# A change to a kernel

A Trainium2 kernel in raw Bass. Each change is traced through the code before it is run; then its result is given, and at the end why.

## The inputs

From the reference program:

~~~python
kernel_name = 'mk_xattn_seq_d1_seqx_r4_8c71c4'
~~~

The reference program's inputs, by name, type and shape:

~~~text
x: float32 [4, 512, 256]
ctx_1024: float32 [4, 1024, 256]
L0_xattn_sa_wq: float32 [256, 256]
L0_xattn_sa_bq: float32 [256]
L0_xattn_sa_wk: float32 [256, 256]
L0_xattn_sa_bk: float32 [256]
L0_xattn_sa_wv: float32 [256, 256]
L0_xattn_sa_bv: float32 [256]
L0_xattn_sa_wo: float32 [256, 256]
L0_xattn_sa_bo: float32 [256]
L0_xattn_ca_wq: float32 [256, 256]
L0_xattn_ca_bq: float32 [256]
L0_xattn_ca_wk: float32 [256, 256]
L0_xattn_ca_bk: float32 [256]
L0_xattn_ca_wv: float32 [256, 256]
L0_xattn_ca_bv: float32 [256]
L0_xattn_ca_wo: float32 [256, 256]
L0_xattn_ca_bo: float32 [256]
L0_xattn_ln1_g: float32 [256]
L0_xattn_ln1_b: float32 [256]
L0_xattn_ln2_g: float32 [256]
L0_xattn_ln2_b: float32 [256]
L0_xattn_ln3_g: float32 [256]
L0_xattn_ln3_b: float32 [256]
L0_xattn_router_w: float32 [256, 8]
L0_xattn_router_b: float32 [8]
L0_xattn_e_w1: float32 [8, 256, 1024]
L0_xattn_e_b1: float32 [8, 1024]
L0_xattn_e_w2: float32 [8, 1024, 256]
L0_xattn_e_b2: float32 [8, 256]
~~~

## The kernel

This version passes the check below. Parts that the changes do not touch are left out, as marked.

~~~python
import concourse.bass as bass
from concourse import mybir
from contextlib import ExitStack
F32 = mybir.dt.float32
BF16 = mybir.dt.bfloat16
I32 = mybir.dt.int32
U32 = mybir.dt.uint32
ACT = mybir.ActivationFunctionType
ALU = mybir.AluOpType
X = mybir.AxisListType.X
P = 128
B, S, SE, D = 4, 512, 1024, 256
H, HD = 16, 16
E, FF = 8, 1024
DC, FC = D // P, FF // P
QT, ET = S // P, SE // P
# ... lines 17 to 23 left out
SCALE = HD ** -0.5
PARTS = 3
# ... lines 26 to 28 left out
KR = NG * HD
# ... lines 30 to 36 left out
LAST_BATCH = TT - QT
EARLY = 2
EARLY_TILES = 4
EARLY_LEAST = 2
ROWS_LAND = 5300
CHOICE, PLACING = 2 * QT + 4, 9
def chosen(b):
    return b * (CHOICE + PLACING) + CHOICE + (b == B - 1)
UNIT_LIST = [(b, 0, u) for b in range(2) for u in range(UNITS)]
for _b in range(B):
    for _u in range(UNITS):
        UNIT_LIST.append((_b, 1, _u))
# ... lines 49 to 54 stand in the diff
    return [((0, 1, 2, 3), 0, P), ((0, 1, 2, 3), 1, 2 * P)] + [((j, j + 1), q, (q + 1) * P) for q in (2, 3) for j in (0, 2)]
def score_groups(kind, kt):
    wide = 1 if kind or kt < 2 else 2 if kt == 2 else 4
    return [tuple(range(j, j + wide)) for j in range(0, G, wide)]
def key_tiles(kind):
    return ET if kind else QT
def closing_unit(b, s):
    if s < 4:
        return b, 0, 2 * (s % 2) + 1
    return b, 1, 2 * ((s - 4) // 2 if s < 8 else s - 8) + 1
class Planner:
# ... lines 66 to 97 left out
    def build(self):
        main, maxima = [], []
        for n, (b, kind, u) in enumerate(UNIT_LIST):
            for kt in range(key_tiles(kind)):
                groups = score_groups(kind, kt)
                for i, js in enumerate(groups):
                    main.append(("score", n, kt, js, i == len(groups) - 1))
            for js, q, keys in max_groups(kind):
                maxima.append(("max", n, js, q, keys))
            maxima.append(("max_rows", n))
        weighs = [("weigh", n, kt) for n, (b, kind, u) in enumerate(UNIT_LIST) for kt in range(key_tiles(kind))]
        turns = [("o_turn", n) for n in range(len(UNIT_LIST))]
        a_chain, k_chain, v_chain, s_chain, c_chain = [], [], [], [], []
        for b in range(B):
            a_chain += [("split", b, s) for s in (0, 2, 1, 3)] + [("values", b, 0, p) for p in range(QT // 2)]
            if b + 1 < B:
                a_chain.append(("load_x", b + 1))
            k_chain += [("split", b, s) for s in (4, 5, 6, 7)]
            v_chain += [("values", b, 1, p) for p in range(ET // 2)]
            if b + 1 < B:
                v_chain.append(("load_ctx", b + 1))
            s_chain += [("att_turn", b, 0), ("out", b, 0), ("stats", b, 0), ("norm", b, 0), ("norm_turn", b, 0), ("split", b, 8), ("split", b, 9)]
            c_chain += [("att_turn", b, 1), ("out", b, 1), ("stats", b, 1), ("norm", b, 1), ("norm_turn", b, 1), ("route", b)]
            if b < B - 1:
                c_chain += [("choose", b), ("place", b)]
        self.tracks = {"weigh": weighs, "turn": turns, "main": main, "max": maxima, "a": a_chain, "k": k_chain, "v": v_chain, "s": s_chain,
                       "c": c_chain}
        self.at_head = {k: 0 for k in self.tracks}
        self.todo_sp = []
        self.max_ahead = self.main_behind = 0.0
        self.unit_cost = {0: 4200.0, 1: 14000.0}
        self.begin()
        while any(self.at_head[k] < len(t) for k, t in self.tracks.items()):
            self.step()
        self.flush_sp(float("inf"))
# ... lines 133 to 141 stand in the diff
            if ev[0] == "weigh" and rows:
                spread.append(rows.pop(0))
        assert not rows
        self.order = spread
        for step, behind in ((("pads",), ("choose", B - 2)), (("first_row",), ("att_turn", B - 1, 1)), (("experts", 0), ("norm", B - 1, 1)), (("experts", 1), ("route", B - 1)),
                             (("rank",), ("experts", 1)), (("experts", 2), ("rank",))):
            self.order.insert(self.order.index(behind) + 1, step)
        return self.order
    def begin(self):
        for ev in (("load_x", 0), ("load_ctx", 0), ("load_res", 0), ("constants",), ("more_constants",)):
            self.order.append(ev)
# ... lines 153 to 156 left out
    def needs(self, ev):
        k, d = ev[0], self.done
        if k == "split":
# ... lines 160 to 176 left out
        if k == "load_x":
            b = ev[1]
            return max(d["values", b - 1, 0, 1], d["split", b - 1, 3]) if ("values", b - 1, 0, 1) in d else None
        if k == "load_ctx":
            b = ev[1]
            return max(d["values", b - 1, 1, 3], d["split", b - 1, 7]) if ("split", b - 1, 7) in d else None
        if k == "max":
# ... lines 184 to 186 left out
            if js[0] == 0 and q == 0:
# ... lines 188 to 191 left out
                if n >= 2 and ("parts", n - 2) not in d:
                    return None
            return ready
        if k == "max_rows":
# ... lines 196 to 198 left out
            return max(d["parts", n] + self.HOP, self.v_slots[0] + self.HOP)
        if k == "score":
            n, kt, js, last = ev[1:]
            if ("rows_in", n) not in d:
# ... lines 203 to 205 left out
            return max(d["rows_in", n] if kt == 0 and js[0] == 0 else 0.0, self.a_slots[0] + self.HOP)
# ... lines 207 to 251 left out
    def place(self, ev, ready):
        k, d = ev[0], self.done
        self.order.append(ev)
        if k == "split":
# ... lines 256 to 268 left out
        elif k in ("load_x", "load_ctx"):
            d[ev] = max(ready, self.free["pool"]) + (9000 if k == "load_x" else 12000)
            self.use("pool", ready, 800)
        elif k == "max":
# ... lines 273 to 281 left out
            if (js, q, keys) == max_groups(kind)[-1]:
                self.order.append(("max_parts", n))
                d["parts", n] = self.use("pool", self.free["dve"] + self.HOP, 1100)
        elif k == "max_rows":
            n = ev[1]
            self.v_job(60, 220, ready)
            self.todo_sp.append((self.v_slots[-1] + self.HOP + 200, ("rows_in", n)))
        elif k == "score":
# ... lines 290 to 295 left out
            if last:
                d["exp", n, kt] = self.a_slots[-1]
                if kind == 0:
                    self.order.append(("mask", n, kt))
# ... lines 300 to 303 left out
        elif k == "weigh":
# ... lines 305 to 309 left out
            tile = sum(key_tiles(x[1]) for x in UNIT_LIST[:n]) + kt
            self.probs[tile % 2] = end
            if (b, kind, u, kt) == (B - 1, 0, UNITS - 1, QT - 1):
                self.order.append(("experts_in",))
            if kt == key_tiles(kind) - 1:
                self.order.append(("o_out", n))
# ... lines 316 to 320 left out
        elif k in ("att_turn", "norm_turn"):
# ... lines 322 to 329 left out
        elif k == "stats":
# ... lines 331 to 333 left out
            if ev[2] == 0:
                b = ev[1]
                if b + 1 < B:
                    self.order.append(("load_res", b + 1))
                    d["load_res", b + 1] = self.free["pool"] + 6000
        elif k == "norm":
# ... lines 340 to 343 left out
            if ev[2] == 0 and ev[1] + 1 < B:
                self.order.append(("add_bias", ev[1] + 1))
# ... lines 346 to 355 left out
        if k == "split" and ev[2] == 9:
            self.held["o_t"] = None
    def flush_sp(self, now):
        left = []
        for ready, ev in sorted(self.todo_sp, key=lambda x: x[0]):
# ... lines 361 to 364 left out
            if guard is None or max(ready, guard) > now:
                left.append((ready, ev))
                continue
            self.order.append(ev)
            self.done[ev] = self.use("sp", max(ready, guard), 700) + ROWS_LAND
        self.todo_sp = left
    def step(self):
# ... lines 372 to 374 left out
        for name, track in self.tracks.items():
            i = self.at_head[name]
            if i < len(track):
                ready = self.needs(track[i])
                if ready is not None:
                    heads.append((name, track[i], ready))
        if not heads:
            times = [max(r, 0.0) for r, _ in self.todo_sp]
# ... lines 383 to 385 left out
        first = min(max(r, now) for _, _, r in heads)
        near = [h for h in heads if max(h[2], now) <= first + self.SOON]
        name, ev, ready = min(near, key=self.rank)
# ... lines 389 to 393 left out
        at = m[i][1] if i < len(m) else len(UNIT_LIST)
# ... lines 395 to 397 left out
        name, ev, ready = head
        now = self.free["pe"]
        act, dve = self.free["act"] - now, self.free["dve"] - now
        if name == "weigh":
            return 0
        if name in ("turn",):
            return 1
        if ev[0] in ("stats", "norm", "max_rows", "load_x", "load_ctx", "choose", "place"):
            return 0.5
        if name == "max":
            return 3 + dve / 1e4 - (2.5 if self.lead() < self.LEAD[0] else 0) + (2 if self.lead() > self.LEAD[1] else 0)
        if name == "main":
            return 3 + act / 1e4
        return 2 if min(act, dve) > 600 else 5
# ... lines 412 to 417 stand in the diff
            k = ev[0]
            if k in ("max", "max_rows", "o_turn", "out", "route", "place"):
                self.v[ev] = v
                v += 1
            elif k in ("split", "values", "score"):
                self.a[ev] = a
                a += 1
            elif k in ("att_turn", "norm_turn"):
                self.a[ev] = a
# ... lines 427 to 432 stand in the diff
                self.tile[ev[1:3]] = len(self.tile)
            elif k == "stats":
                self.ln[ev[1:]] = len(self.ln)
            elif k == "mask":
                self.masks[ev[1:]] = len(self.masks)
        assert self.pv == self.tile
        assert [ev[1] for ev in ORDER if ev[0] == "max_rows"] == [ev[1] for ev in ORDER if ev[0] == "o_out"] == list(range(len(UNIT_LIST)))
    def last_pv(self, b, kind, u):
        return self.pv[UNIT_NO[b, kind, u], key_tiles(kind) - 1]
    def last_max(self, n):
        js, q, keys = max_groups(UNIT_LIST[n][1])[-1]
        return self.v["max", n, js, q, keys]
NO = Numbers()
SPLIT_AT = [ev[1:] for ev in ORDER if ev[0] == "split"]
def decoder_layer(nc, a, out):
    ctx = ExitStack()
    with ctx:
        def sb(name, shape, dt=F32):
            return ctx.enter_context(nc.sbuf_tensor(name, shape, dt))
        def sem(name):
            return ctx.enter_context(nc.semaphore(name))
# ... lines 454 to 470 left out
        ln_gb = sb("ln_gb", [P, 6, D])
# ... lines 472 to 475 left out
        router_b = sb("router_b", [P, E])
# ... lines 477 to 481 left out
        const_in = sem("const_in")
        cross_in = sem("cross_in")
        const_made = sem("const_made")
        const_cast = sem("const_cast")
        w_in = [sem("w_in0"), sem("w_in1")]
        route = sem("route")
        rank_full = sem("rank_full")
        slots_ready = sem("slots_ready")
        scattered = sem("scattered")
        xt_in, ctx_in, x_in = sem("xt_in"), sem("ctx_in"), sem("x_in")
        v_full, v_free = sem("v_full"), sem("v_free")
        a_full, a_free = sem("a_full"), sem("a_free")
# ... lines 494 to 499 stand in the diff
        maxp_ready = sem("maxp_ready")
        max_in = [sem(f"max_in{i}") for i in range(AHEAD_ROWS)]
        pv_done = sem("pv_done")
        o_out = sem("o_out")
        recip_done = sem("recip_done")
        stats_done, mean_ready, eps_added, rstd_ready = sem("stats_done"), sem("mean_ready"), sem("eps_added"), sem("rstd_ready")
        y_ready = sem("y_ready")
        bias_added = sem("bias_added")
        centred, scaled = sem("centred"), sem("scaled")
        kept = sem("kept")
        passed = sem("passed")
        last_wo = sb("w_ca_wo", [P, DC, D])
        router_w = sb("w_router", [P, DC, E])
# ... lines 513 to 530 left out
        b1 = sb("b1", [P, E * FC])
        gelu_warm = sb("gelu_warm", [P, 1])
        att_ctx = ExitStack()
        def sba(name, shape, dt=F32):
            return att_ctx.enter_context(nc.sbuf_tensor(name, shape, dt))
        w = {n: sba("w_" + n, [P, DC, D]) for n in ("sa_wq", "sa_wk", "sa_wv", "sa_wo", "ca_wq", "ca_wk", "ca_wv")}
        w["ca_wo"] = last_wo
        out_b = sba("out_b", [P, 2, D])
        mask_q = sba("mask_q", [P, P], BF16)
        parts = [sba(f"parts{i}", [P, PARTS, S], BF16) for i in range(2)]
        rest = [sba(f"rest{i}", [P, S]) for i in range(2)]
        self_stacks = [t[:, :, :].rearrange("p o n -> p (o n)").bitcast(BF16).rearrange("p (h t) -> p h t", h=H) for t in big]
        q_stack = [self_stacks[0], sba("q_stack_cross", [P, H, S], BF16)]
        k_stack = [self_stacks[1], sba("k_stack_cross", [P, H, SE], BF16)]
        v_ext = [sba("v_self", [P, QT, H, 2 * HD]), sba("v_cross", [P, ET, H, 2 * HD])]
        probs = [sba(f"probs{i}", [P, G, S]) for i in range(2)]
        o_sb = [sba(f"o_sb{i}", [P, S]) for i in range(2)]
        y = [y_self, y_cross]
        max_q = [sba(f"max_q{i}", [P, G * QT]) for i in range(2)]
        max_r = sba("max_r", [P, G * QT])
        max_p = [sba(f"max_p{i}", [P, PARTS, G * QT], BF16) for i in range(2)]
        max_t = [sba(f"max_t{i}", [PARTS * G * QT, P], BF16) for i in range(2)]
        recip = sba("recip", [P, QT, G])
# ... lines 554 to 566 stand in the diff
            if s < 2:
                return "sa_wq", xt, "sa_bq", s, 0
            if s < 4:
                return "sa_wk", xt, "sa_bk", s - 2, 0
            if s < 8:
                return "ca_wk", ctxt, "ca_bk", (s - 4) // 2, S * (s % 2)
            return "ca_wq", o_t, "ca_bq", s - 8, 0
        def load_weights(sp, e, i):
            sp.dma_start(w1[i][:, :, :], a["e_w1"][bass.ds(e, 1)].rearrange("o (c p) n -> p (o c) n", p=P)).then_inc(w_in[i], 16)
            sp.dma_start(w2[i][:, :, :], a["e_w2"][bass.ds(e, 1)].rearrange("o (c p) n -> p (o c) n", p=P)).then_inc(w_in[i], 16)
        ONE_PAIR = float.fromhex("0x1.007f000000000p+0")
        def ones_rows(stack):
            return stack[KR:KM, :, :].rearrange("p h t -> p (h t)").bitcast(F32)
        class Routing:
            def __init__(self, space, t0, t1):
# ... lines 582 to 586 left out
                self.segment, self.total = (self.take(n * E).rearrange("p (e t) -> p e t", e=E) for _ in range(2))
# ... lines 588 to 596 left out
            def choose(self, step):
# ... lines 598 to 601 left out
                step(vec.tensor_tensor(self.one_hot, self.idx_f.unsqueeze(3).to_broadcast([P, 2, n, E]),
                                       expert_no[:, :].unsqueeze(1).unsqueeze(1).to_broadcast([P, 2, n, E]), ALU.is_equal))
# ... lines 604 to 609 left out
            def place(self, step, bank):
# ... lines 611 to 615 left out
                step(vec.tensor_tensor(self.slot, self.running, self.total, ALU.subtract))
                step(vec.tensor_tensor(self.slot, self.slot, within, ALU.add))
                step(vec.tensor_tensor(self.slot, self.slot, expert_end[:, :].unsqueeze(2).to_broadcast([P, E, n]), ALU.add))
                step(vec.tensor_tensor(self.picked, self.one_hot, self.slot.rearrange("p e t -> p t e").unsqueeze(1).to_broadcast([P, 2, n, E]),
                                       ALU.mult),
                     vec.tensor_tensor(expert_end[:, :], expert_end[:, :], self.running[:, :, n - 1], ALU.add))
                step(vec.reduce_sum(self.slot_f, self.picked, X))
                vec.tensor_copy(x2_all[:, self.t0:self.t0 + n, D + 1], self.idx_f[:, 0, :]).then_inc(slots_ready, 1)
                return vec.tensor_copy(self.slot_i, self.slot_f)
        batch_rows = [Routing(route_space, b * QT, (b + 1) * QT) for b in range(B)]
        def route_at(b):
# ... lines 627 to 632 stand in the diff
            with nc.allow_non_contiguous_dma(reason="two columns of 256 numbers"):
                for n in ("sa_bq", "sa_bk"):
                    sp.dma_start(bias[n][:, :], a[n].rearrange("(c p) -> p c", p=P)).then_inc(bias_in, 16)
            sp.dma_start(w["sa_wv"][:, :, :], a["sa_wv"].rearrange("(c p) n -> p c n", p=P)).then_inc(wv_in, 16)
            for n in ("ca_wk", "ca_wv"):
                sp.dma_start(w[n][:, :, :], a[n].rearrange("(c p) n -> p c n", p=P)).then_inc(cross_in, 16)
            with nc.allow_non_contiguous_dma(reason="four columns of 256 numbers"):
                for n in ("ca_bk", "sa_bv", "ca_bq", "ca_bv"):
                    sp.dma_start(bias[n][:, :], a[n].rearrange("(c p) -> p c", p=P)).then_inc(more_bias_in, 16)
            for ev in ORDER:
                k = ev[0]
# ... lines 644 to 649 stand in the diff
                        sp.wait_ge(pv_done, NO.last_pv(*before) + 1)
                    for part in range(PARTS):
# ... lines 652 to 673 stand in the diff
                    if b:
                        sp.wait_ge(pv_done, NO.last_pv(b - 1, kind, u) + 1)
                    sp.wait_ge(v_free, NO.v["max_rows", n] + 1)
                    sp.dma_start(q_stack[kind][KR:KM, G * u:G * (u + 1), :].rearrange("p h t -> p (h t)").rearrange("p (c t) -> p c t", t=P),
                                 max_t[n % 2][:, :]).then_inc(max_in[n % AHEAD_ROWS], 16)
                elif k == "experts_in":
                    sp.wait_ge(pv_done, NO.last_pv(B - 1, 0, UNITS - 1) + 1)
                    for i in range(2):
                        load_weights(sp, i, i)
            sp.wait_ge(pads_ready, 1)
            sp.wait_ge(early_ready, 1)
# ... lines 685 to 690 left out
            sp.wait_ge(a_full, max(NO.a[ev] for ev in NO.a if ev[0] in ("split", "values") and ev[1] == B - 1 and ev[2] < 8) + 1)
# ... lines 692 to 697 left out
            sp.dma_start(b2[:, :, :], a["e_b2"].rearrange("(o e) n -> o e n", o=1).to_broadcast([P, E, D])).then_inc(moe_const, 16)
        def attention_gpsimd(pool):
# ... lines 700 to 705 left out
            for ev in ORDER:
                k = ev[0]
                if k == "load_x":
                    b = ev[1]
                    if b:
                        pool.wait_ge(a_full, max(NO.a["split", b - 1, 3], NO.a["split", b - 1, 1], NO.a["values", b - 1, 0, 1]) + 1)
                    pool.dma_start(xt[:, :, :], xt_d[:, :, b * S:(b + 1) * S]).then_inc(xt_in, 16)
                elif k == "load_ctx":
                    b = ev[1]
                    if b:
                        pool.wait_ge(a_full, max(NO.a["split", b - 1, 7], NO.a["values", b - 1, 1, 3]) + 1)
# ... lines 717 to 722 left out
                elif k == "constants":
                    nc.gpsimd.memset(neg_half[:, :], -0.5).then_inc(const_made, 1)
                    nc.gpsimd.memset(ident[:, :], 0.0).then_inc(const_made, 1)
                    nc.gpsimd.memset(mask_q[:, :], 0.0).then_inc(const_made, 1)
                    nc.gpsimd.memset(before_b[:, :], 1.0).then_inc(const_made, 1)
                    nc.gpsimd.memset(ones_b[:, :], 1.0).then_inc(const_made, 1)
                    nc.gpsimd.iota(expert_i[:, :], [[1, E]], base=0, channel_multiplier=0).then_inc(const_made, 1)
                    nc.gpsimd.iota(token_i[:, :], [[P, TT]], base=0, channel_multiplier=1).then_inc(const_made, 1)
                    pool.wait_ge(const_made, 7)
                    nc.gpsimd.affine_select(out=ident[:, :], in_=ident[:, :], compare_op=ALU.not_equal, fill=1.0, base=0,
                                            pattern=[[-1, P]], channel_multiplier=1).then_inc(const_made, 1)
                    nc.gpsimd.affine_select(out=mask_q[:, :], in_=mask_q[:, :], compare_op=ALU.is_ge, fill=NEG, base=0,
                                            pattern=[[-1, P]], channel_multiplier=1).then_inc(const_made, 1)
                    nc.gpsimd.affine_select(out=before_b[:, :], in_=before_b[:, :], compare_op=ALU.is_gt, fill=0.0, base=0,
                                            pattern=[[1, P]], channel_multiplier=-1).then_inc(const_made, 1)
# ... lines 738 to 746 stand in the diff
                    nc.gpsimd.memset(pad_rows, 0.0).then_inc(moe_made, 1)
# ... lines 748 to 763 stand in the diff
                    diagonal = probs[NO.tile[n, kt] % 2][:, :, kt * P:(kt + 1) * P]
                    nc.gpsimd.affine_select(out=diagonal, in_=diagonal, compare_op=ALU.is_ge, fill=0.0, base=0,
                                            pattern=[[0, G], [1, P]], channel_multiplier=-1).then_inc(masked, 1)
                elif k == "max_parts":
                    n = ev[1]
                    i = n % 2
                    pool.wait_ge(v_free, NO.last_max(n) + 1)
                    if n >= 2:
                        pool.wait_ge(v_full, NO.v["max_rows", n - 2] + 1)
                    if n:
                        pool.wait_ge(maxp_ready, n)
                    nc.gpsimd.tensor_copy(max_p[i][:, 0, :], max_q[i][:, :]).then_inc(maxp_step, 1)
                    pool.wait_ge(maxp_step, 3 * n + 1)
                    nc.gpsimd.tensor_tensor(max_r[:, :], max_q[i][:, :], max_p[i][:, 0, :], ALU.subtract).then_inc(maxp_step, 1)
# ... lines 778 to 780 left out
                    nc.gpsimd.tensor_tensor(max_p[i][:, 2, :], max_r[:, :], max_p[i][:, 1, :], ALU.subtract).then_inc(maxp_ready, 1)
                elif k == "add_bias":
                    b = ev[1]
                    if b == 0:
                        pool.wait_ge(const_in, 16 * N_LOADS)
                    pool.wait_ge(x_in, 16 * (b + 1))
                    nc.gpsimd.tensor_tensor(xres[:, :, :], xres[:, :, :], out_b[:, 0:1, :].to_broadcast([P, QT, D]), ALU.add).then_inc(bias_added, 1)
# ... lines 788 to 793 left out
                elif k == "norm":
# ... lines 795 to 797 left out
                    gam, bet = (ln_gb[:, 2 * kind + i:2 * kind + i + 1, :].to_broadcast([P, QT, D]) for i in range(2))
# ... lines 799 to 805 left out
                    else:
                        nc.gpsimd.tensor_tensor(dst, yk[:, :, :], out_b[:, 1:2, :].to_broadcast([P, QT, D]), ALU.add).then_inc(kept, 1)
# ... lines 808 to 829 left out
        def attention_tensor(pe):
# ... lines 831 to 836 left out
            def a_next(n):
                if n >= AS:
                    pe.wait_ge(a_free, n - AS + 1)
# ... lines 840 to 846 left out
            for ev in ORDER:
                k = ev[0]
                if k == "split":
                    b, s = ev[1:]
                    wname, src, _, ch, t0 = projection(s)
# ... lines 852 to 857 left out
                    else:
                        if b == 0:
                            pe.wait_ge(const_in, 16 * N_LOADS)
                        pe.wait_ge(a_free, NO.a["norm_turn", b, 0] + DC)
# ... lines 862 to 881 left out
                elif k == "max":
                    n, js, q, keys = ev[1:]
                    b, kind, u = UNIT_LIST[n]
                    if js[0] == 0 and q == 0:
                        for s in stacks_of(kind, u):
                            pe.wait_ge(stack_in[s], PER_SPLIT * (b + 1))
                        if kind == 0 and n == 0:
                            pe.wait_ge(const_made, 10)
                            pe.wait_ge(const_cast, 1)
                    slot = v_next(ev)
                    for i, j in enumerate(js):
# ... lines 893 to 902 left out
                elif k == "max_rows":
                    n = ev[1]
                    slot = v_next(ev)
                    pe.wait_ge(maxp_ready, n + 1)
                    nc.tensor.transpose(slot[0:PARTS * G * QT, 0:P // 2].bitcast(BF16), max_p[n % 2][:, :, :].rearrange("p j c -> p (j c)"),
                                        ident_b[:, :]).then_inc(v_full, 1)
                elif k == "score":
                    n, kt, js, last_of_tile = ev[1:]
                    b, kind, u = UNIT_LIST[n]
                    if kt == 0 and js[0] == 0:
                        pe.wait_ge(max_in[n % AHEAD_ROWS], 16 * (n // AHEAD_ROWS + 1))
# ... lines 914 to 920 stand in the diff
                    for i, j in enumerate(js):
                        lhs = k_stack[kind][0:KM, G * u + j, kt * P:(kt + 1) * P]
                        last = nc.tensor.matmul(bank[:, i * cols:(i + 1) * cols], lhs, q_stack[kind][0:KM, G * u + j, q0:S],
                                                start=True, stop=True)
                    last.then_inc(a_full, 1)
                elif k == "weigh":
                    n, kt = ev[1:]
                    b, kind, u = UNIT_LIST[n]
                    q0 = 0 if kind else kt * P
                    if kt == 0 and n:
                        pe.wait_ge(o_out, n)
                    js = score_groups(kind, kt)[-1]
                    pe.wait_ge(a_free, max(NO.a["score", n, kt, js, True], NO.a["values", b, kind, kt // 2]) + 1)
                    if not kind:
                        pe.wait_ge(masked, NO.masks[n, kt] + 1)
                    for j in range(G):
                        last = nc.tensor.matmul(o_bank[32 * j:32 * (j + 1), q0:S], v_ext[kind][:, kt, G * u + j, :],
# ... lines 938 to 950 left out
                elif k == "out":
                    b, kind = ev[1:]
                    pe.wait_ge(a_free, NO.a["att_turn", b, kind] + DC)
                    if b == 0 and kind == 0:
                        pe.wait_ge(const_in, 16 * N_LOADS)
                    slot = v_next(ev)
                    for t in range(QT):
                        for kk in range(DC):
                            last = nc.tensor.matmul(slot[:, t * D:(t + 1) * D], o_t[:, kk, t * P:(t + 1) * P],
                                                    w["ca_wo" if kind else "sa_wo"][:, kk, :], start=(kk == 0), stop=(kk == DC - 1))
# ... lines 961 to 984 left out
                elif k == "route":
                    b = ev[1]
                    pe.wait_ge(a_free, NO.a["norm_turn", b, 1] + DC)
                    slot = v_next(ev)[:, route_at(b):]
                    for q in range(QT):
                        for kk in range(DC):
                            last = nc.tensor.matmul(slot[:, q * E:(q + 1) * E], o_t[:, kk, q * P:(q + 1) * P], router_w[:, kk, :],
                                                    start=(kk == 0), stop=(kk == DC - 1))
                    last.then_inc(v_full, 1)
        def attention_scalar(sc):
            sc.wait_ge(bias_in, 32)
            nc.scalar.activation(gelu_warm[:, :], bias["sa_bq"][:, 0:1], ACT.Exp)
            others = [False]
            def other_biases():
                if not others[0]:
                    sc.wait_ge(more_bias_in, 64)
                    others[0] = True
            def to_o_t(n, bname=None):
                for ch in range(DC):
                    sc.wait_ge(a_full, n + ch + 1)
                    kw = {"bias": bias[bname][:, ch:ch + 1]} if bname else {}
                    nc.scalar.activation(o_t[:, ch, :], a_bank[(n + ch) % AS][:, :], ACT.Identity, **kw).then_inc(a_free, 1)
            for ev in ORDER:
                k = ev[0]
                if k == "split":
                    b, s = ev[1:]
                    _, _, bname, ch, _ = projection(s)
                    no, n = NO.split[ev], NO.a[ev]
                    i = no % 2
# ... lines 1014 to 1020 stand in the diff
                    nc.scalar.activation(rest[i][:, :], a_bank[n % AS][:, :], ACT.Identity, bias=bias[bname][:, ch:ch + 1])
                    nc.scalar.activation(parts[i][:, 0, :], a_bank[n % AS][:, :], ACT.Identity, bias=bias[bname][:, ch:ch + 1]).then_inc(a_free, 1)
                elif k == "values":
                    b, kind, pair = ev[1:]
                    n = NO.a[ev]
                    if b:
                        sc.wait_ge(pv_done, NO.pv[UNIT_NO[b - 1, kind, UNITS - 1], 2 * pair + 1] + 1)
                    sc.wait_ge(a_full, n + 1)
                    nc.scalar.activation(v_ext[kind][:, 2 * pair:2 * pair + 2, :, 0:HD],
                                         a_bank[n % AS][:, :].rearrange("p (t h d) -> p t h d", t=2, d=HD), ACT.Identity).then_inc(a_free, 1)
                elif k == "score":
# ... lines 1032 to 1035 left out
                    if js[0] == 0 and tile >= 2:
                        sc.wait_ge(pv_done, tile - 1)
                    at = NO.a[ev]
                    sc.wait_ge(a_full, at + 1)
                    nc.scalar.activation(probs[tile % 2][:, js[0]:js[-1] + 1, q0:S],
                                         a_bank[at % AS][:, 0:len(js) * (S - q0)].rearrange("p (j t) -> p j t", j=len(js)), ACT.Exp,
                                         scale=SCALE).then_inc(a_free, 1)
                elif k == "o_out":
                    n = ev[1]
                    b, kind, u = UNIT_LIST[n]
                    if n >= 2:
                        sc.wait_ge(v_full, NO.v["o_turn", n - 2] + 1)
                    sc.wait_ge(pv_done, NO.last_pv(b, kind, u) + 1)
# ... lines 1049 to 1054 left out
                elif k == "experts":
                    part = ev[1]
                    if part == 0:
                        sc.wait_ge(early_ready, 1)
                        sc.wait_ge(b1_in, 16)
                        nc.scalar.activation(gelu_warm[:, :], b1[:, 0:1], ACT.Gelu).then_inc(warmed, 1)
                        sc.sem_inc(early.gelu_done, HB)
                    early_part(sc, part, lambda g: activate_tile(sc, early, expert_of(part), g))
        def attention_vector(dve):
# ... lines 1064 to 1076 left out
            for ev in ORDER:
# ... lines 1078 to 1095 left out
                elif k == "o_turn":
# ... lines 1097 to 1103 left out
                    heads = v_slot[NO.v[ev] % VS][:, 0:S].rearrange("p (q h e) -> p q h e", q=QT, e=2 * HD)
                    nc.vector.reciprocal(recip[:, :, :], heads[:, :, :, HD]).then_inc(recip_done, 1)
                    turned += 1
                    dve.wait_ge(recip_done, turned)
                    nc.vector.tensor_tensor(y[kind][:, :, G * HD * u:G * HD * (u + 1)].rearrange("p q (h d) -> p q h d", d=HD),
                                            heads[:, :, :, 0:HD], recip[:, :, :].unsqueeze(3).to_broadcast([P, QT, G, HD]),
# ... lines 1110 to 1123 left out
                    dve.wait_ge(v_free, NO.v["out", b, kind] + 1)
                    for q in range(QT):
                        nc.vector.bn_stats(stats[:, q, :], y[kind][:, q, :]).then_inc(stats_done, 1)
                    dve.wait_ge(stats_done, QT * (m + 1))
                    for q in range(QT):
                        nc.vector.bn_aggr(mv[:, q, :], stats[:, q, :]).then_inc(mean_ready, 1)
                elif k == "norm":
                    b, kind = ev[1:]
                    m = NO.ln[b, kind]
                    yk = y[kind]
                    dve.wait_ge(rstd_ready, m + 1)
# ... lines 1135 to 1140 stand in the diff
                    nc.vector.memset(ones_rows(k_stack[0]), ONE_PAIR).then_inc(const_cast, 1)
                    nc.vector.memset(v_ext[0][:, :, :, HD:HD + 1], 1.0).then_inc(const_cast, 1)
                    nc.vector.memset(v_ext[0][:, :, :, HD + 1:], 0.0).then_inc(const_cast, 1)
                elif k == "more_constants":
                    nc.vector.tensor_copy(expert_no[:, :], expert_i[:, :]).then_inc(const_cast, 1)
                    nc.vector.tensor_copy(x2_all[:, :, D], token_i[:, :]).then_inc(const_cast, 1)
                    dve.wait_ge(const_cast, 6)
# ... lines 1148 to 1153 stand in the diff
                    batch_rows[b].choose(route_step)
                    assert routed[0] == chosen(b)
                elif k == "place":
                    b = ev[1]
                    dve.wait_ge(v_full, NO.v[ev] + 1)
                    if b:
                        dve.wait_ge(scattered, 16 * 2 * QT * b)
                    last = batch_rows[b].place(route_step, v_slot[NO.v[ev] % VS])
                    last.then_inc(v_free, 1)
                    dve.wait_ge(v_free, NO.v[ev] + 1)
                    dve.sem_inc(slots_ready, 1)
                    if b < B - 2:
                        continue
                    align_step(nc.vector.tensor_tensor(early_f[:, :], expert_end[:, :], expert_row[:, :], ALU.subtract),
# ... lines 1168 to 1173 left out
                    align_step(nc.vector.tensor_scalar(expert_from[:, :], early_f[:, :], float(P), None, ALU.mult),
                               nc.vector.memset(early_first_i[:, 0:1], 0),
                               nc.vector.tensor_copy(early_first_i[:, 1:2], early_f[:, 0:1]),
                               nc.vector.tensor_scalar(early_first_i[:, 2:3], early_tiles_i[:, 0:1], 1, None, ALU.subtract))
# ... lines 1178 to 1199 left out
                elif k == "route":
                    b = ev[1]
                    dve.wait_ge(v_full, NO.v[ev] + 1)
                    nc.vector.tensor_tensor(logits[:, b * QT:(b + 1) * QT, :], v_slot[NO.v[ev] % VS][:, route_at(b):route_at(b) + QT * E].rearrange("p (q e) -> p q e", e=E),
                                            router_b[:, :].unsqueeze(1).to_broadcast([P, QT, E]), ALU.add).then_inc(v_free, 1)
# ... lines 1205 to 1234 left out
        moe_const, b1_in = sem("moe_const"), sem("b1_in")
# ... lines 1236 to 1271 left out
        def expert_tiles(eng, flow, e, body):
            first = eng.value_load(flow.first[0:1, bass.ds(e, 1)], min_val=0, max_val=flow.most)
            count = eng.value_load(flow.tiles[0:1, bass.ds(e, 1)], min_val=1, max_val=flow.most_tiles)
            with eng.Fori(0, count) as i:
                body(nc.s_assert_within(eng.snap(first + i), 0, flow.most - 1,
                                        skip_runtime_bounds_check_because="all experts' tiles together are at most so many"), i)
            return first + count
        def early_tiles(eng, e):
            return eng.value_load(early_tiles_i[0:1, e:e + 1], min_val=EARLY_LEAST, max_val=EARLY_TILES)
        def first_of_second(eng):
            return nc.s_assert_within(eng.snap(eng.value_load(early_first_i[0:1, 1:2], min_val=EARLY_LEAST, max_val=EARLY_TILES)), EARLY_LEAST, EARLY_TILES,
                                      skip_runtime_bounds_check_because="the first expert has at most EARLY_TILES")
        def early_count(eng):
            return eng.value_load(early_first_i[0:1, 1:2], min_val=EARLY_LEAST, max_val=EARLY_TILES) + early_tiles(eng, 1)
        def early_head(eng):
            return eng.value_load(early_first_i[0:1, 2:3], min_val=EARLY_LEAST - 1, max_val=EARLY_TILES - 1)
        def expert_of(part):
            return 0 if part < 2 else 1
        def early_part(eng, part, body):
            if part == 0:
                with eng.Fori(0, early_head(eng)) as i:
                    body(nc.s_assert_within(eng.snap(i), 0, EARLY_TILES - 2, skip_runtime_bounds_check_because="it has at most EARLY_TILES"))
            elif part == 1:
                body(nc.s_assert_within(eng.snap(early_head(eng)), EARLY_LEAST - 1, EARLY_TILES - 1,
                                        skip_runtime_bounds_check_because="it has at most EARLY_TILES"))
            else:
                first = eng.value_load(early_first_i[0:1, 1:2], min_val=EARLY_LEAST, max_val=EARLY_TILES)
                with eng.Fori(part - 2, early_tiles(eng, 1)) as i:
                    body(nc.s_assert_within(eng.snap(first + i), EARLY_LEAST, EARLY * EARLY_TILES - 1,
# ... lines 1301 to 1324 left out
        def activate_tile(sc, flow, e, g):
            for f in range(FC):
                sc.wait_ge(flow.h_full, g * FC + f + 1)
                nc.scalar.activation(hidden[:, f, :], h_bank[f % HB][:, 0:P], ACT.Gelu,
                                     bias=b1[:, bass.ds(e * FC + f, 1)]).then_inc(flow.gelu_done, 1)
# ... lines 1330 to 1365 left out
        def count_tiles(dve):
            step = lambda *ins: last_step(dve, *ins)
            step(nc.vector.tensor_tensor(tiles_f[:, :], expert_end[:, :], expert_from[:, :], ALU.subtract))
# ... lines 1369 to 1375 left out
            step(nc.vector.tensor_tensor(first_f[:, :], tiles_run[:, :], tiles_f[:, :], ALU.subtract))
            nc.vector.tensor_copy(first_i[:, :], first_f[:, :]).then_inc(counts_ready, 1)
            step(nc.vector.tensor_tensor(shifted[:, :, :], logits[:, :, :], top_val[:, :, 0:1].to_broadcast([P, TT, E]), ALU.subtract))
            nc.vector.tensor_tensor(second[:, :], top_val[:, :, 1], top_val[:, :, 0], ALU.subtract).then_inc(shift_ready, 1)
        block = ctx.enter_context(nc.Block())
        @block.sync
        def _(sp):
# ... lines 1383 to 1420 left out
        def _(pool):
# ... lines 1422 to 1440 left out
        def _(pe):
# ... lines 1442 to 1446 left out
            with pe.Fori(0, E // 2) as pair:
                for i in range(2):
                    pe.wait_ge(w_in[i], pair * 32 + 32)
                    expert_tiles(pe, main, 2 * pair + i, lambda g, _: multiply_tile(pe, main, i, g))
# ... lines 1451 to 1461 left out
        def _(sc):
            attention_scalar(sc)
            sc.wait_ge(counts_ready, 1)
            sc.wait_ge(early.gelu_done, early_count(sc) * FC + HB)
            sc.sem_inc(main.gelu_done, HB)
            with sc.Fori(0, E // 2) as pair:
                for i in range(2):
                    expert_tiles(sc, main, 2 * pair + i, lambda g, _: activate_tile(sc, main, 2 * pair + i, g))
            sc.wait_ge(shift_ready, 1)
            nc.scalar.activation(exps[:, :, :], shifted[:, :, :], ACT.Exp).then_inc(exp_ready, 1)
            nc.scalar.activation(second[:, :], second[:, :], ACT.Exp).then_inc(exp_ready, 1)
            sc.wait_ge(step_ready, 1)
            nc.scalar.activation(prob_step[:, :], prob_step[:, :], ACT.Exp).then_inc(w_ready, 1)
            sc.wait_ge(top_w_ready, 1)
# ... lines 1476 to 1478 left out
            for n in range(TT // FT):
                sc.wait_ge(move_ready, n + 1)
# ... lines 1481 to 1485 left out
        def _(dve):
# ... lines 1487 to 1497 left out
            with dve.Fori(0, E // 2) as pair:
                for i in range(2):
                    expert_tiles(dve, main, 2 * pair + i, lambda g, _: finish_tile(dve, main, 2 * pair + i, g))
# ... lines 1501 to 1510 left out
            nc.vector.tensor_tensor(prob_step[:, :], prob_step[:, :], exp_sum[:, :], ALU.subtract).then_inc(step_ready, 1)
# ... lines 1512 to 1528 left out
            def stretch(n):
                x2 = x2_all[:, n * FT:(n + 1) * FT, 0:D]
                gam, bet = (ln_gb[:, i:i + 1, :].to_broadcast([P, FT, D]) for i in (4, 5))
# ... lines 1532 to 1539 left out
_INS = ["x", "xT", "ctxT"] + [f"{k}_{n}" for k in ("sa", "ca") for n in ("wq", "bq", "wk", "bk", "wv", "bv", "wo", "bo")] + [
    "ln1_g", "ln1_b", "ln2_g", "ln2_b", "ln3_g", "ln3_b", "router_w", "router_b", "e_w1", "e_b1", "e_w2", "e_b2"]
def heads_last(v):
    return v.reshape(*v.shape[:-1], DC, P // HD, HD).swapaxes(-1, -2).reshape(v.shape)
def kernel(**inputs):
# ... lines 1545 to 1552 left out
    for n in ("sa_wq", "sa_wk", "ca_wq", "ca_wk", "sa_bq", "sa_bk", "ca_bq", "ca_bk"):
        given[n] = heads_last(given[n])
    given["e_b1"] = given["e_b1"].reshape(E, FC, P).transpose(2, 0, 1).reshape(P, E * FC)
    nc = _bacc.Bacc("TRN2", target_bir_lowering=False, num_devices=1)
    arrays, aps = {}, {}
    for name in _INS:
        v = _np.ascontiguousarray(given[name])
        arrays[f"in_{name}"] = v
        aps[name] = nc.dram_tensor(f"in_{name}", v.shape, _mybir.dt.from_np(v.dtype), kind="ExternalInput").ap()
# ... lines 1562 to 1565 left out
~~~

## The check

Each version is built for the chip and then run in the instruction-level simulator with its race detector on. The run must end, and the outputs must be finite and agree with the reference within bounds. A version can fail by a data race, a semaphore race, a deadlock, NaN or inf, wrong values, a read of memory that it has not written, or a refusal by the build. The simulator fills memory that was never written with NaN and refuses most reads of bytes that still belong to an earlier tile. The race detector takes semaphore waits and drains, with what follows from them, as order. Queue order serves between TensorE's matmuls and transposes, except in the row-tile case below; on another engine it does not order a compute instruction's write after an earlier compute instruction's read, whatever the distance. It also counts as data races, when nothing orders them, two engines on one PSUM bank and 32-partition quadrant, reads included; two matmuls from different row tiles of one tiling mode into one bank and quadrant; and two Pool instructions in which different Q7 cores both read or both write the same 16 partitions, the cores being counted from each operand's start partition. A wait on an engine's compute instruction covers its earlier compute instructions. Most reads of SBUF or PSUM bytes last written under another tensor's name are refused, padding included.

## Change 1, to the kernel above

~~~diff
--- before.py
+++ after.py
@@ -49,6 +49,9 @@
         if _b + 2 < B:
             UNIT_LIST.append((_b + 2, 0, _u))
 UNIT_NO = {unit: n for n, unit in enumerate(UNIT_LIST)}
+def on_vector_split(b, s):
+    return b == 0 and s in (2, 3)
+LATE = [("sa_wo", "sa_bo", "ca_bo", "ln1_g", "ln1_b"), ("ca_wq", "ln2_g", "ln2_b", "e_b1"), ("ca_wo", "router_w", "ln3_g", "ln3_b", "router_b")]
 def max_groups(kind):
     if kind:
         return [((j,), q, SE) for j in range(G) for q in range(QT)]
@@ -133,9 +136,9 @@
         rows, spread = [], []
         for ev in self.order:
             spread.append(ev)
-            if ev == ("split", 0, 3):
-                spread.append(("more_loads",))
-            if ev == ("max_parts", 3):
+            if ev[0] == "rows_in" and ev[1] < len(LATE):
+                spread.append(("late_loads", ev[1]))
+            if ev == ("rows_in", len(LATE)):
                 spread.append(("add_bias", 0))
             if ev[0] == "place":
                 rows += [("scatter", ev[1] * QT + t, k) for t in range(QT) for k in range(2)]
@@ -412,6 +415,7 @@
 ORDER = Planner().build()
 class Numbers:
     def __init__(self):
+        self.by_pool, self.by_vector = {}, {}
         self.v, self.a, self.split, self.pv, self.tile, self.ln, self.masks = {}, {}, {}, {}, {}, {}, {}
         v = a = 0
         for ev in ORDER:
@@ -427,6 +431,8 @@
                 a += DC
             if k == "split":
                 self.split[ev] = len(self.split)
+                whose = self.by_vector if on_vector_split(*ev[1:]) else self.by_pool
+                whose[ev] = len(whose)
             elif k == "weigh":
                 self.pv[ev[1:]] = len(self.pv)
             elif k == "score" and ev[-1]:
@@ -494,6 +500,7 @@
         rest_done = sem("rest_done")
         middle_done = sem("middle_done")
         split_done = sem("split_done")
+        first_rest, first_middle, first_split = sem("first_rest"), sem("first_middle"), sem("first_split")
         stack_in = [sem(f"stack_in{s}") for s in range(SPLITS)]
         masked = sem("masked")
         maxp_step = sem("maxp_step")
@@ -554,13 +561,20 @@
         xt_d = a["xT"].rearrange("(c p) t -> p c t", p=P)
         ctx_d = a["ctxT"].rearrange("(c p) t -> p c t", p=P)
         x_d = a["x"].rearrange("(t p) d -> p t d", p=P)
-        N_LOADS = 3 + 1 + 2 + 6 + 1
+        ROWS_OF = {n: out_b[:, i, :] for i, n in enumerate(("sa_bo", "ca_bo"))}
+        ROWS_OF.update((n, ln_gb[:, i, :]) for i, n in enumerate(("ln1_g", "ln1_b", "ln2_g", "ln2_b", "ln3_g", "ln3_b")))
+        ROWS_OF["router_b"] = router_b[:, :]
+        N_LOADS = sum(len(names) for names in LATE) - 1
         def split_target(s):
             if s in (0, 1, 8, 9):
                 return q_stack[s // 8], 8 * (s % 2), 0, Q_PART
             if s in (2, 3):
                 return k_stack[0], 8 * (s % 2), 0, K_PART
             return k_stack[1], 8 * ((s - 4) // 2), S * (s % 2), K_PART
+        def finishing(ev):
+            if on_vector_split(*ev[1:]):
+                return first_rest, first_middle, first_split, NO.by_vector[ev]
+            return rest_done, middle_done, split_done, NO.by_pool[ev]
         def stacks_of(kind, u):
             return (u // 2, 2 + u // 2) if kind == 0 else (4 + 2 * (u // 2), 5 + 2 * (u // 2), 8 + u // 2)
         def projection(s):
@@ -627,6 +641,15 @@
             return 512 if b == B - 1 else 0
         CASTS = 8
         PER_SPLIT = 16 * NG
+        def finish_split(eng, ops, ev):
+            rest_made, middle, whole, own = finishing(ev)
+            i = NO.split[ev] % 2
+            eng.wait_ge(a_free, NO.a[ev] + 1)
+            ops.tensor_tensor(rest[i][:, :], rest[i][:, :], parts[i][:, 0, :], ALU.subtract).then_inc(rest_made, 1)
+            eng.wait_ge(rest_made, own + 1)
+            ops.tensor_copy(parts[i][:, 1, :], rest[i][:, :]).then_inc(middle, 1)
+            eng.wait_ge(middle, own + 1)
+            ops.tensor_tensor(parts[i][:, 2, :], rest[i][:, :], parts[i][:, 1, :], ALU.subtract).then_inc(whole, 1)
         def attention_sync(sp):
             for n in ("sa_wq", "sa_wk"):
                 sp.dma_start(w[n][:, :, :], a[n].rearrange("(c p) n -> p c n", p=P)).then_inc(first_in, 16)
@@ -644,6 +667,7 @@
                 if k == "split":
                     b, s = ev[1:]
                     no = NO.split[ev]
+                    _, middle, whole, own = finishing(ev)
                     stack, h0, t0, group_parts = split_target(s)
                     if b:
                         before = closing_unit(b - 1, s)
@@ -652,22 +676,21 @@
                         if part == 0:
                             sp.wait_ge(a_free, NO.a[ev] + 1)
                         elif part == 1:
-                            sp.wait_ge(middle_done, no + 1)
+                            sp.wait_ge(middle, own + 1)
                         else:
-                            sp.wait_ge(split_done, no + 1)
+                            sp.wait_ge(whole, own + 1)
                         for g in range(NG):
                             if group_parts[g] == part:
                                 sp.dma_start(stack[g:KR:NG, h0:h0 + 8, t0:t0 + S], parts[no % 2][:, part, :]).then_inc(stack_in[s], 16)
-                elif k == "more_loads":
-                    for n in ("sa_wo", "ca_wq", "ca_wo"):
-                        sp.dma_start(w[n][:, :, :], a[n].rearrange("(c p) n -> p c n", p=P)).then_inc(const_in, 16)
-                    sp.dma_start(router_w[:, :, :], a["router_w"].rearrange("(c p) n -> p c n", p=P)).then_inc(const_in, 16)
-                    for i, n in enumerate(("sa_bo", "ca_bo")):
-                        sp.dma_start(out_b[:, i, :], a[n].rearrange("(o n) -> o n", o=1).to_broadcast([P, D])).then_inc(const_in, 16)
-                    for i, n in enumerate(("ln1_g", "ln1_b", "ln2_g", "ln2_b", "ln3_g", "ln3_b")):
-                        sp.dma_start(ln_gb[:, i, :], a[n].rearrange("(o n) -> o n", o=1).to_broadcast([P, D])).then_inc(const_in, 16)
-                    sp.dma_start(b1[:, :], a["e_b1"]).then_inc(b1_in, 16)
-                    sp.dma_start(router_b[:, :], a["router_b"].rearrange("(o n) -> o n", o=1).to_broadcast([P, E])).then_inc(const_in, 16)
+                elif k == "late_loads":
+                    for n in LATE[ev[1]]:
+                        if n == "e_b1":
+                            sp.dma_start(b1[:, :], a[n]).then_inc(b1_in, 16)
+                        elif n in ROWS_OF:
+                            sp.dma_start(ROWS_OF[n], a[n].rearrange("(o n) -> o n", o=1).to_broadcast(list(ROWS_OF[n].shape))).then_inc(const_in, 16)
+                        else:
+                            target = router_w if n == "router_w" else w[n]
+                            sp.dma_start(target[:, :, :], a[n].rearrange("(c p) n -> p c n", p=P)).then_inc(const_in, 16)
                 elif k == "rows_in":
                     n = ev[1]
                     b, kind, u = UNIT_LIST[n]
@@ -738,9 +761,6 @@
                 elif k == "more_constants":
                     pool.wait_ge(const_made, 10)
                     nc.gpsimd.memset(ones_rows(k_stack[1]), ONE_PAIR).then_inc(const_made, 1)
-                    pool.wait_ge(const_made, 11)
-                    nc.gpsimd.memset(v_ext[1][:, :, :, HD:HD + 1], 1.0).then_inc(const_made, 1)
-                    nc.gpsimd.memset(v_ext[1][:, :, :, HD + 1:], 0.0).then_inc(const_made, 1)
                 elif k == "pads":
                     pool.wait_ge(kept, NO.ln[B - 1, 0] + 1)
                     pool.wait_ge(a_full, NO.a["norm_turn", B - 1, 0] + DC)
@@ -748,16 +768,8 @@
                     nc.gpsimd.iota(pad_i[:, :], [[0, 1]], base=2 * TOK, channel_multiplier=1).then_inc(moe_made, 1)
                     pool.wait_ge(moe_made, 2)
                     nc.gpsimd.tensor_copy(pad_rows[:, D:D + 1], pad_i[:, :]).then_inc(pads_ready, 1)
-                elif k == "split":
-                    b, s = ev[1:]
-                    no = NO.split[ev]
-                    i = no % 2
-                    pool.wait_ge(a_free, NO.a[ev] + 1)
-                    nc.gpsimd.tensor_tensor(rest[i][:, :], rest[i][:, :], parts[i][:, 0, :], ALU.subtract).then_inc(rest_done, 1)
-                    pool.wait_ge(rest_done, no + 1)
-                    nc.gpsimd.tensor_copy(parts[i][:, 1, :], rest[i][:, :]).then_inc(middle_done, 1)
-                    pool.wait_ge(middle_done, no + 1)
-                    nc.gpsimd.tensor_tensor(parts[i][:, 2, :], rest[i][:, :], parts[i][:, 1, :], ALU.subtract).then_inc(split_done, 1)
+                elif k == "split" and not on_vector_split(*ev[1:]):
+                    finish_split(pool, nc.gpsimd, ev)
                 elif k == "mask":
                     n, kt = ev[1:]
                     pool.wait_ge(a_free, NO.a["score", n, kt, score_groups(0, kt)[-1], True] + 1)
@@ -914,7 +926,8 @@
                         if n == 0:
                             pe.wait_ge(const_cast, 4)
                         elif kind and b == 0 and u == 0:
-                            pe.wait_ge(const_made, 13)
+                            pe.wait_ge(const_made, 11)
+                            pe.wait_ge(const_cast, CASTS + 2)
                     bank = a_next(NO.a[ev])
                     q0 = 0 if kind else kt * P
                     cols = S - q0
@@ -1014,7 +1027,8 @@
                     if no >= 2:
                         b_old, s_old = SPLIT_AT[no - 2]
                         sc.wait_ge(stack_in[s_old], PER_SPLIT * (b_old + 1))
-                        sc.wait_ge(split_done, no - 1)
+                        _, _, whole, own = finishing(("split", b_old, s_old))
+                        sc.wait_ge(whole, own + 1)
                     if s >= 4:
                         other_biases()
                     sc.wait_ge(a_full, n + 1)
@@ -1135,6 +1149,8 @@
                     for q in range(QT):
                         nc.vector.tensor_scalar(yk[:, q, :], yk[:, q, :], mv[:, q, 0:1], rstd[:, q:q + 1], ALU.subtract,
                                                 ALU.mult).then_inc(centred, 1)
+                elif k == "split" and on_vector_split(*ev[1:]):
+                    finish_split(dve, nc.vector, ev)
                 elif k == "constants":
                     dve.wait_ge(const_made, 8)
                     nc.vector.tensor_copy(ident_b[:, :], ident[:, :]).then_inc(const_cast, 1)
@@ -1148,6 +1164,8 @@
                     nc.vector.tensor_scalar(expert_row[:, :], expert_no[:, :], float(CAP), None, ALU.mult).then_inc(const_cast, 1)
                     nc.vector.tensor_scalar(expert_end[:, :], expert_no[:, :], float(CAP), None, ALU.mult).then_inc(const_cast, 1)
                     dve.wait_ge(const_cast, CASTS)
+                    nc.vector.memset(v_ext[1][:, :, :, HD:HD + 1], 1.0).then_inc(const_cast, 1)
+                    nc.vector.memset(v_ext[1][:, :, :, HD + 1:], 0.0).then_inc(const_cast, 1)
                 elif k == "choose":
                     b = ev[1]
                     dve.wait_ge(v_free, NO.v["route", b] + 1)
~~~

### Trace

1. The hunks, in order.
- `on_vector_split` is true for splits (0,2) and (0,3); `LATE` holds three lists of 5, 4 and 5 names.
- Planner: `more_loads` goes; `late_loads` n follows `rows_in` n for n = 0, 1, 2; `add_bias` 0 follows `rows_in` 3.
- `Numbers`: counters `by_pool`, `by_vector`.
- Semaphores `first_rest`, `first_middle`, `first_split`.
- `ROWS_OF` views of `out_b`, `ln_gb`, `router_b`; `N_LOADS` recomputed; `finishing`.
- `finish_split` on `rest[i]`, `parts[i]`.
- Sync: waits through `finishing`; `late_loads` on `const_in`, `b1_in`.
- GpSimd: the two `v_ext[1]` memsets and their `const_made` 11 wait go; the split is skipped for vector splits.
- Tensor: `const_made` 11 and `const_cast` 10.
- Scalar: waits `whole` of split `no - 2`.
- Vector: `finish_split` for two splits; two `v_ext[1]` memsets on `const_cast`.

2. `N_LOADS`. 5 + 4 + 5 − 1 = 13, as before (3+1+2+6+1). The names are three weights, `router_w`, two `out_b` rows, six `ln_gb` rows, `router_b`, and `e_b1` on `b1_in`. `const_in` ends at 208 and every printed waiter asks for `16 * N_LOADS` = 208, the full count. `w["ca_wo"] = last_wo` serves the `else` branch. Each row view has shape [128, 256] or [128, 8], equal to the old broadcasts.

3. Can the later loads close a cycle? `late_loads` 2 follows `rows_in` 2 on the sync queue, which waits `v_free` for `max_rows` 2. The waiters on 208 are tensor `out` (0,0), tensor `split` (0,8) and (0,9), and GpSimd `add_bias` 0.
- `UNIT_LIST` begins with (0,0,u) and then (1,0,u). `stacks_of` uses `u // 2` over two stacks, and `recip` has G = 4 heads of 16, so UNITS = 4 and units 0 to 3 are batch 0's self units.
- `out` (0,0) consumes all four units, whose `score` needs `rows_in` n in the planner. So `rows_in` 0 to 3 precede it in `ORDER`, and so do the three `late_loads`. Splits (0,8) and (0,9) come later in `s_chain`.
- `add_bias` 0 stands after `rows_in` 3, hence after `late_loads` 2. `flush_sp` sorts by `ready`, and `max_rows` are placed in order of n.
Each wait points at an earlier event of `ORDER`.

4. What needs `add_bias` 0? It writes `xres`, read after `out` (0,0), which step 3 places later. On GpSimd it waits for 208 and `x_in` 16. GpSimd work queued behind it (`mask`, later `max_parts`) is not needed by `rows_in` 2, which precedes it in `ORDER`. For `rows_in` 0 to 3, b = 0, so only the `v_free` wait applies. `load_res` 1 is appended at `stats` (0,0), after it. The reader's `bias_added` wait is in left-out lines.

5. Are late-loaded bytes read before they land? `b1` is read after `sc.wait_ge(b1_in, 16)`. `sa_wo` and `ca_wq` are read after the tensor engine's wait for 208; `ca_wo` and `router_w` are read later on that same queue, behind that wait. GpSimd reads `out_b` and `ln_gb` after `add_bias` 0, which holds the 208 wait and precedes `norm` (0,0). Vector reads `router_b` after `v_full` of `route`, raised by matmuls behind the 208 wait.

6. Split counters. `a_chain` orders batch 0 as s = 0, 2, 1, 3; `k_chain` splits may interleave. `by_vector` gives (0,2) → 0 and (0,3) → 1. `by_pool` numbers the other 38 from 0 to 37 in `ORDER` order, which is GpSimd's program order. Only GpSimd increments `rest_done`, `middle_done`, `split_done`; only vector increments the `first_*` three. For (0,3): vector waits `first_rest` ≥ 2, `first_middle` ≥ 2; sync waits `first_middle` ≥ 2, `first_split` ≥ 2. For the last pool split the waits are 38. One engine per semaphore leaves one increment for each wait.

7. Inside `finish_split` on vector. The Trainium skill, "VectorE: DVE Perf Modes", warns that a same-engine read-after-write needs a semaphore. The subtract writes `rest[i]`, the copy waits `rest_made`; the copy writes `parts[i][:, 1, :]`, the last subtract waits `middle`. The first read waits `a_free` ≥ `NO.a[ev] + 1`, raised by the scalar activation into `parts[i][:, 0, :]`, which covers the earlier one into `rest[i]`. All operands are SBUF, start at partition 0, shape [128, 512], f32 and bf16 mixed; no two inputs start in different quadrants.

8. Reuse of slot `no % 2` across engines. Take no interleaving: (0,0) slot 0 pool, (0,2) slot 1 vector, (0,1) slot 0 pool, (0,3) slot 1 vector, then a pool split on slot 0 and another on slot 1. Before overwriting slot 1 for no = 5, scalar waits `stack_in[3]` ≥ `PER_SPLIT` for the DMA reads and `first_split` ≥ 2 for the vector reads. For no = 3 it waits `first_split` ≥ 1. GpSimd's writes to `parts[1][:, 1:3]` at no = 5 wait `a_free` of that split, raised after those scalar waits, so they follow vector's writes and the DMA reads. The lookup by `SPLIT_AT[no - 2]` holds for any interleaving.

9. Does the removed GpSimd split block carry a wait that neighbours used? For (0,2), (0,3) GpSimd loses `a_free` waits. `load_x` 1 has its own `a_full` wait over splits 3, 1 and `values`; `mask` waits `a_free` of its score; `max_parts` waits `v_free`. None leaned on it. On vector the new `a_free` waits point at the same event's scalar work, which waits on `a_full` and on split `no - 2`, earlier in `ORDER`; no cycle forms.

10. `const_cast` counts. `constants`: the copy and three memsets make 4. `more_constants`: two copies make 6, two `tensor_scalar` make 8 = `CASTS`, the new memsets make 10 = `CASTS + 2`. Vector alone increments it in the printed lines, so the waits for 1, 4, 6, 8 meet the same increments. `const_made`: 7 + 3 + 1 = 11, matching the new tensor wait; the removed wait for 11 only preceded the moved memsets. No printed line still waits for 12 or 13.

11. `v_ext[1]`. The memsets write columns 16 and 17 to 31 of each head, disjoint; scalar `values` writes 0 to 15. The reader is `weigh` of a cross unit. Cross units enter `UNIT_LIST` with (0,1,0) first, and its first `score` (`kt == 0 and js[0] == 0`, n ≠ 0) waits `const_cast` ≥ 10. Its `weigh` comes later on the tensor queue, since it waits `a_free` of that score. The memsets are written under the name `v_cross` before any read. The first memset is strided f32 in SBUF, the form already run for `v_ext[0]`, legal on VectorE.

12. Space: three semaphores more; SBUF and PSUM are unchanged.

13. Weighing. No step reached a fault. The riskiest new access is vector's work on `rest[i]` and `parts[i]` shared with GpSimd, closed by `sc.wait_ge(whole, own + 1)` with the `stack_in[s_old]` wait; next is `v_ext[1]`, closed by `pe.wait_ge(const_cast, CASTS + 2)`. Planner lines left out hold the remaining doubt. The version should pass.

Verdict before the run: it passes the check (chance of passing: 85 in 100).

### Result

The version failed with a data race.

~~~text
RaceCondition: Serialization hazard (Pool instruction with Q7 core 0 writing SBUF partitions 96-111 then Pool instruction with Q7 core 6 writing SBUF partitions 96-111): the earlier instruction is Pool instruction #19 and engine Pool is only synchronized with Pool instructions through #18 when the current instruction issues; two Q7 cores both reading, or both writing, the same 16 SBUF partitions at the same time can corrupt data and hang the Pool engine (seen on trn2 hardware). Make the Pool engine wait for the earlier instruction's completion before it issues the current one.
Earlier instruction:
I-1252 :  PL Memset wait:S[const_made]>=10 out=[dt.float32@k_stack_cross_set+786432:[[8192, 3], [1, 8192]]] mode=Const constant=1065369472  update:S[const_made]++1
Current instruction:
I-1254 :  PL TensorTensor wait:S[a_free]>=1 out=[dt.float32@rest0_set:[[512, 128], [1, 512]]] in=[dt.float32@rest0_set:[[512, 128], [1, 512]], dt.bfloat16@parts0_set:[[1536, 128], [1, 512]]] op=AluOpType.subtract  update:S[rest_done]++1
~~~

## Trying a fix

Both instructions in the message are Pool's. The earlier, I-1252, is `nc.gpsimd.memset(ones_rows(k_stack[1]), ONE_PAIR)`: offset 786432 over a row of 8192 is partition 96, so its core 0 takes partitions 96-111. The current one, I-1254, is the first subtract in `finish_split`; `rest0` starts at partition 0, so core 6 takes them. Its `a_free` wait says nothing about Pool instruction #19. The deleted `pool.wait_ge(const_made, 11)` ordered the memset before all later Pool work, not only the moved memsets, contrary to step 10. A repair can supply Pool's wait for that memset before its next compute instruction. The wait goes back directly behind the memset, so it covers whichever event follows. The other printed Pool compute operands show no second such change of start partition.

~~~diff
--- before.py
+++ after.py
@@ -762,4 +762,5 @@
                     pool.wait_ge(const_made, 10)
                     nc.gpsimd.memset(ones_rows(k_stack[1]), ONE_PAIR).then_inc(const_made, 1)
+                    pool.wait_ge(const_made, 11)
                 elif k == "pads":
                     pool.wait_ge(kept, NO.ln[B - 1, 0] + 1)
~~~

Const_made reaches 7 + 3 + 1 = 11 with this memset, so Pool's wait is met by its own earlier work and cannot deadlock. It orders instruction #19 before the subtract and all later Pool instructions. No memory and no increment is added, and the tensor engine's wait for 11 stays right. The remaining risk is a second fault behind this one, in left-out planner lines or in the splits moved to the Vector engine. Chance of passing: 92 in 100.

The patched version passed the check.

The run confirms that Pool's wait for the `ones_rows` memset removes the hazard and that nothing else in the change fails the check; the patched version was not run on a chip. The patch cures the fault. It gives up only the overlap of that memset with the next GpSimd work, which the kernel before the change did not have either. `pad_rows` has its definition in left-out lines, so its start partition is not settled by the printed code.

## Why change 1 failed

The rule that decides the case comes from the check: two Pool instructions in which different Q7 cores both read or both write the same 16 partitions must be ordered, the cores being counted from each operand's start partition. The tensors need not overlap. Before the change, the wait that stood between the `ones_rows` memset and the `v_ext[1]` memsets gave this order.

The Trainium skill, "GPSIMD Engine Reference", says consecutive Pool instructions are no barrier between cores. The message says that such a pair can corrupt data and hang the Pool engine, as seen on trn2 hardware.

The trace in hindsight. Step 10 went wrong: "the removed wait for 11 only preceded the moved memsets." It treated the wait as serving the two moved lines alone. Step 9 listed lost waits only for the removed split block, and no step looked at the new neighbour of the `ones_rows` memset.

The printed code showed it. `ones_rows` slices `stack[KR:KM, :, :]`, a start other than partition 0, since `stack[g:KR:NG, ...]` fills the rows below `KR`. `begin` places the constants before the splits, and split (0,0) stays on GpSimd, writes 128 partitions from 0 and waits only `a_free` before its first subtract. The value of `KR` rests on a left-out line and was not needed to raise the suspicion.

The semaphore counts of steps 2, 6 and 10 (208, 38, 10, 11) hold. Step 13's "No step reached a fault" followed from the gap.

To carry over. When GpSimd instructions move to another engine and a wait on GpSimd's own semaphore goes with them, check which earlier GpSimd instruction that wait completed and what now follows it. If different Q7 cores, counted from each operand's start partition, both read or both write the same 16 partitions in the two, even in different tensors, the later one must be ordered after the earlier, by that wait, another that covers it, or an explicit drain.
